# A change to a kernel

A Trainium2 kernel in raw Bass. Each change is traced through the code before it is run; then its result is given, and at the end why.

## The inputs

The reference program's inputs, by name, type and shape:

~~~text
x: float32 [64, 128, 128]
adj: float32 [64, 128, 128]
L0_gnn_att_w: float32 [256]
L0_gnn_att_b: float32 []
L1_gnn_W1: float32 [256, 128]
L1_gnn_b1: float32 [128]
L1_gnn_W2: float32 [128, 128]
L1_gnn_b2: float32 [128]
L1_gnn_gamma: float32 [128]
L1_gnn_beta: float32 [128]
~~~

## The kernel

This version passes the check below. Parts that the changes do not touch are left out, as marked.

~~~python
from contextlib import ExitStack
import concourse.bass as bass
from concourse import mybir
NB = 64
N = 128
D = 128
GB = 4
NG = NB // GB
W = GB * N
CH = 4
T = CH * 128
TILES = GB + 1
# ... lines 13 to 20 left out
ROW_STEPS, COL_STEPS, DENSE_ROW_STEPS = 28, 14, 8
# ... lines 22 to 31 left out
GROUP_STEPS = """loaded adj_loaded adjt_loaded xt_loaded xm2 lr sqx x2 x2m lpn pn pcl at1 at2 xcol lrc rowsb rowst_ps rowst d2 bj_ps
lg bjs esig esigc lse den nm denc lnn lnd ls lsc uu ucl l1 l2 qe q2e w0 dl w1 wt mm sw xmp sqm sws uqm lun un zz ez
ga tx hh bns bna vare lv rs x1s x1a x1t_ps x1t scan degs dega off offc mid rank vt bsq bdiff bad
held bc bm rbm rpn xmr mmr run th dec rd newton
fin1 fin2 fin3 fbns fbna fvare flv frs fout stored rows frows cols""".split()
# ... lines 37 to 39 left out
def two_graph_layers(nc, x_n, x_t, adj_n, adj_t, att_w, att_b, W1, b1, W2, b2, gamma, beta,
                     c_f32, c_fp16, c_sel, out, groups=NG):
    with ExitStack() as ctx:
        def sb(name, shape, dt=F32):
            return ctx.enter_context(nc.sbuf_tensor(name, shape, dt))
        sem = {n: ctx.enter_context(nc.semaphore(f"s_{n}"))
                                 for n in GROUP_STEPS + ["e_" + b for b in BATCH_STEPS] + ONCE_STEPS
                                 + ["dense_" + d for d in DENSE_STEPS]
                                 }
# ... lines 49 to 89 left out
        sqx, bjs, esig, lse, den, nm, lnn, lnd, ls, uw, ucl, l1, l2, qe, q2e, w0, dl, w1, wt = (
            sb(n, [128, W]) for n in "sqx bjs esig lse den nm lnn lnd ls uw ucl l1 l2 qe q2e w0 dl w1 wt".split())
# ... lines 92 to 107 left out
        lrs = sb("lrs", [128, 2 * GB])
        sws = sb("sws", [128, 2 * GB])
# ... lines 110 to 113 left out
        offc = sb("offc", [128, GB])
# ... lines 115 to 140 left out
        g_x1, g_x1t, g_hi, g_hj = xts[:, 0:128], xts[:, 128:256], xts[:, 256:384], xts[:, 384:512]
        g_h, g_z, g_sq, g_o = xm2[:, 0:128], xm2[:, 128:256], xm2[:, 256:384], xm2[:, 384:512]
        g_adj, g_adjt, g_rows, g_out = adjs[:, 0:128], adjt[:, 0:128], sqx[:, 0:128], fo[:, 0:128]
        g_ss, g_lv, g_r, g_w, g_deg, g_var, g_lv2, g_rs = (fbns[:, k:k + 1] for k in range(8))
        g_tiny = dict(vare=g_var, rs=g_rs, ra=fbns[:, 8:9], rb=fbns[:, 9:10], rsn=fbns[:, 10:11])
        g_bns, g_mv = bns[:, 0:6], mv[:, 0:2]
        banks = [ctx.enter_context(nc.psum_tensor(f"bank{k}", [128, 512], F32)) for k in range(8)]
        vg_ps, h_ps, y_ps = (b[:, :] for b in banks[0:3])
        o_ps, ie_ps, off_ps = banks[3][:, 0:128], banks[3][:, 128:128 + CH], banks[3][:, 136:136 + GB]
        lg_ps = banks[4][:, :]
        d2_ps = banks[5][:, :]
# ... lines 152 to 158 stand in the diff
            return t[:, bass.ds(b * width, width)]
        def cut(u):
            return slice(128 * u, 128 * (u + 1))
        def wide(a):
            return a.rearrange("p (b n) -> p b n", b=GB)
        def spread(col):
            return col.unsqueeze(2).to_broadcast([128, GB, 128])
        def settle(eng):
            eng.wait_ge(sem["ones"], 2)
        class Chain:
            def __init__(self, eng, sem_, steps):
# ... lines 170 to 186 left out
        def reuse(g, k):
            if first(g) and k < 3:
                return None
            return TILES * g + k - (5, 3, 3, 2, 2)[k] + 1
        def first(g):
            return isinstance(g, int) and g == 0
# ... lines 193 to 203 left out
        def _(sp):
# ... lines 205 to 224 left out
            def load_x(g):
                if not first(g):
                    sp.wait_ge(sem["d2"], g)
                    sp.wait_ge(sem["lr"], g)
# ... lines 229 to 253 left out
        def _(pool):
            tt = nc.gpsimd.tensor_tensor
            ones_c = ones_f[:, 0:GB]
            cols, rows = Chain(pool, sem["cols"], COL_STEPS), Chain(pool, sem["rows"], ROW_STEPS)
# ... lines 258 to 264 left out
            def rank_edges(g):
                settle(pool)
                pool.wait_ge(sem["scan"], g + 1)
                pool.wait_ge(sem["offc"], g + 1)
                if not first(g):
                    pool.wait_ge(sem["vt"], g)
                tt(wide(rank[:, :]), wide(scan[:, :]), spread(offc[:, :]), ALU.add).then_inc(sem["rank"], 1)
# ... lines 272 to 274 left out
            def weights(g):
# ... lines 276 to 291 left out
            def hold(g):
# ... lines 293 to 295 left out
                pool.wait_ge(sem["cols"], COL_STEPS * g + COL_STEPS)
# ... lines 297 to 300 left out
            def cols_1(g):
                cols.start(g)
# ... lines 303 to 308 left out
                cols(tt(vv[:, BB, :], c["bc"], ones_c, ALU.mult), wait=False)
                cols(tt(vv[:, X2, :], c["x2"], ones_c, ALU.mult), wait=False)
# ... lines 311 to 314 left out
                cols(tt(c["hbm"], c["bm"], half_c[:, :], ALU.mult))
                cols(tt(c["be"], c["hbm"], c["bc"], ALU.mult), wait=False)
            def cols_2(g):
                pool.wait_ge(sem["at1"], g + 1)
                pool.wait_ge(sem["at2"], g + 1)
                cols(tt(c["dat"], c["at1"], c["at2"], ALU.subtract))
                pool.wait_ge(sem["rpn"], g + 1)
                cols(tt(c["fac0"], c["dat"], c["rpn"], ALU.mult))
                cols(tt(c["fac"], c["fac0"], half_c[:, :], ALU.mult))
                pool.wait_ge(sem["lrc"], g + 1)
                cols(tt(vv[:, RR, :], lrs[:, 1:2 * GB:2], c["fac"], ALU.mult), wait=False)
                cols(tt(c["lcol"], lrs[:, 0:2 * GB:2], c["fac"], ALU.mult))
                cols(tt(vv[:, LL, :], c["lcol"], attb[:, :].to_broadcast([128, GB]), ALU.add))
            def split_rows(g):
# ... lines 329 to 331 left out
                cols(tt(rowsb[:, 0:ROWS], vals[:, :], ones_r, ALU.mult))
                cols(tt(q1[:, :], vals[:, :], rowsb[:, 0:ROWS], ALU.subtract))
                cols(tt(rowsb[:, ROWS:2 * ROWS], q1[:, :], ones_r, ALU.mult))
                cols(tt(q2[:, :], q1[:, :], rowsb[:, ROWS:2 * ROWS], ALU.subtract))
                tt(rowsb[:, 2 * ROWS:3 * ROWS], q2[:, :], ones_r, ALU.mult).then_inc(sem["rowsb"], 1)
                pool.wait_ge(sem["rowsb"], g + 1)
                cols.end()
            def rows_1(g):
                rows.start(g)
                pool.wait_ge(sem["held"], g + 1)
                pool.wait_ge(sem["sws"], g + 1)
                rows(tt(c["c1"], sws[:, 0:2 * GB:2], sws[:, 1:2 * GB:2], ALU.add))
# ... lines 344 to 392 left out
            def finish(g):
# ... lines 394 to 402 left out
                pool.wait_ge(sem["e_osb"], GB * g + GB)
# ... lines 404 to 408 left out
            def body(a, b, e, f):
                if b is not None:
                    hold(b)
                if a is not None:
                    cols_1(a)
                    cols_2(a)
                    split_rows(a)
                if b is not None:
                    rows_1(b)
                    rows_2(b)
                    rows_3(b)
                    rows_4(b)
                    h_part(b)
# ... lines 422 to 431 stand in the diff
        @block.scalar
        def _(act):
            fn = nc.scalar.activation
            nc.scalar.preload_act_table_set("natural_log_exp_and_others")
            act.wait_ge(sem["const"], 16 * 11)
            act.wait_ge(sem["ones"], 1)
            fn(selb[:, :], self_, ACT.Copy).then_inc(sem["selb"], 1)
            fn(identb[:, :], ident, ACT.Copy).then_inc(sem["selb"], 1)
            fn(colb[:, :], col_i1, ACT.Copy).then_inc(sem["selb"], 1)
            def l0_x(g):
                act.wait_ge(sem["xt_loaded"], 16 * g + 16)
                if not first(g):
                    act.wait_ge(sem["d2"], g)
                fn(xm2[:, :], xts[:, :], ACT.Copy, scale=-2.0).then_inc(sem["xm2"], 1)
                settle(act)
                act.wait_ge(sem["loaded"], 16 * g + 16)
# ... lines 448 to 458 stand in the diff
                act.wait_ge(sem["lpn"], g + 1)
                fn(c["pn"], c["lpn"], ACT.Exp, scale=0.5).then_inc(sem["pn"], 1)
            def l0_atanh(g):
                act.wait_ge(sem["pcl"], g + 1)
                fn(c["at1"], c["pcl"], ACT.Ln, bias=one1[:, :]).then_inc(sem["at1"], 1)
                fn(c["at2"], c["pcl"], ACT.Ln, bias=one1[:, :], scale=-1.0).then_inc(sem["at2"], 1)
            def l0_rows(g):
                act.wait_ge(sem["rowst_ps"], g + 1)
                if not first(g):
                    act.wait_ge(sem["d2"], g)
                    act.wait_ge(sem["bj_ps"], g)
                    act.wait_ge(sem["lg"], g)
                fn(rowst[:, :], rt_ps[0:PARTS * ROWS, :], ACT.Copy).then_inc(sem["rowst"], 1)
            def l0_bc(g):
                act.wait_ge(sem["bj_ps"], g + 1)
                if not first(g):
                    act.wait_ge(sem["den"], g)
                fn(bjs[:, :], bj_ps, ACT.Copy).then_inc(sem["bjs"], 1)
# ... lines 477 to 481 left out
            def l0_lse(g):
                act.wait_ge(sem["esigc"], g + 1)
                if not first(g):
                    act.wait_ge(sem["q2e"], g)
                fn(lse[:, :], esig[:, :], ACT.Ln, bias=one1[:, :]).then_inc(sem["lse"], 1)
            def l0_logs(g):
                act.wait_ge(sem["nm"], g + 1)
                fn(lnn[:, :], nm[:, :], ACT.Ln).then_inc(sem["lnn"], 1)
                act.wait_ge(sem["denc"], g + 1)
                fn(lnd[:, :], den[:, :], ACT.Ln).then_inc(sem["lnd"], 1)
# ... lines 492 to 500 left out
            def l0_w0(g):
                act.wait_ge(sem["q2e"], g + 1)
                if not first(g):
                    act.wait_ge(sem["wt"], g)
                fn(w0[:, :], q2e[:, :], ACT.Exp, scale=-1.0).then_inc(sem["w0"], 1)
            def l0_m(g):
                act.wait_ge(sem["sw"], g + 1)
                if not first(g):
                    act.wait_ge(sem["rows"], ROW_STEPS * g - ROW_STEPS + 1)
                fn(sws[:, :], sw_ps, ACT.Copy).then_inc(sem["sws"], 1)
                act.wait_ge(sem["xmp"], g + 1)
                if not first(g):
                    act.wait_ge(sem["mmr"], g)
                fn(sqm[:, :], m_ps, ACT.Square).then_inc(sem["sqm"], 1)
            def l0_un(g):
                act.wait_ge(sem["uqm"], g + 1)
                fn(c["lun"], c["uqm"], ACT.Ln).then_inc(sem["lun"], 1)
                act.wait_ge(sem["lun"], g + 1)
                fn(c["un"], c["lun"], ACT.Exp, scale=0.5).then_inc(sem["un"], 1)
            def l0_ez(g):
                act.wait_ge(sem["zz"], g + 1)
                fn(c["ez"], c["zz"], ACT.Exp, scale=2.0).then_inc(sem["ez"], 1)
# ... lines 523 to 527 left out
            def l0_x1t(g):
# ... lines 529 to 531 left out
                fn(x1t[:, :], lg_ps, ACT.Copy).then_inc(sem["x1t"], 1)
# ... lines 533 to 536 left out
            def split0(g, half):
                act.wait_ge(sem["e_tab"], 2 * g + half + 1)
                if not first(g):
                    act.wait_ge(sem["e_hps"], TILES * g)
                fn(tb[:, 2 * half:2 * half + 2, 0, :], tab_ps[half].rearrange("p (b k) -> p b k", b=2),
                   ACT.Copy).then_inc(sem["e_t0"], 1)
            def split1(g, half):
                act.wait_ge(sem["e_r1"], 2 * g + half + 1)
                fn(tb[:, 2 * half:2 * half + 2, 1, :], r1[:, half, :].rearrange("p (b k) -> p b k", b=2),
                   ACT.Copy).then_inc(sem["e_t1"], 1)
            def distance(g, k):
                q = TILES * g + k
# ... lines 549 to 560 left out
            def relu(g, k):
                q = TILES * g + k
                act.wait_ge(sem["e_hps"], q + 1)
                if not (first(g) and k == 0):
                    act.wait_ge(sem["e_yps"], q)
                fn(ht[:, :], h_ps, ACT.Relu, bias=b1c[:, :]).then_inc(sem["e_ht"], 1)
            def keep_y(g, k):
                q, s = TILES * g + k, slot(k)
                act.wait_ge(sem["e_yps"], q + 1)
                if reuse(g, k) is not None:
                    act.wait_ge(sem["e_ops"], GB * g if k == 0 else GB * g + k - 2)
                    act.wait_ge(sem["e_lnv"], reuse(g, k))
                fn(z[:, s, :], y_ps, ACT.Copy).then_inc(sem["e_z"], 1)
                if not (first(g) and k == 0):
                    act.wait_ge(sem["e_ss"], q)
                for n in range(CH):
                    last = fn(sq[:, cut(n)], y_ps[:, cut(n)], ACT.Square, accum_out=ss[:, s, n:n + 1])
                last.then_inc(sem["e_ss"], 1)
            def inv_std(g, k):
                q, s = TILES * g + k, slot(k)
                act.wait_ge(sem["e_ss"], q + 1)
                fn(lnv[:, s, :], ss[:, s, :], ACT.Ln, scale=1.0 / D, bias=eps1[:, :]).then_inc(sem["e_lnv"], 1)
                act.wait_ge(sem["e_lnv"], q + 1)
                if reuse(g, k) is not None:
                    act.wait_ge(sem["e_sit"], reuse(g, k))
                fn(rstd[:, s, :], lnv[:, s, :], ACT.Exp, scale=-0.5).then_inc(sem["e_rstd"], 1)
            def finish(g):
                act.wait_ge(sem["fvare"], g + 1)
                fn(f["lv"], f["vare"], ACT.Ln).then_inc(sem["flv"], 1)
                act.wait_ge(sem["flv"], g + 1)
                fn(f["rs"], f["lv"], ACT.Exp, scale=-0.5).then_inc(sem["frs"], 1)
            def store(g):
                act.wait_ge(sem["fout"], g + 1)
                act.dma_start(grp(out, g), fo[:, :]).then_inc(sem["stored"], 16)
# ... lines 595 to 673 stand in the diff
                with act.Fori(0, NB) as b:
                    act.wait_ge(sem["dense_loaded"], 32 * b + 32)
                    fn(g_x1, bt(x1_all, b), ACT.Copy).then_inc(sem["dense_x1"], 1)
                    act.wait_ge(sem["dense_x1t_ps"], b + 1)
                    fn(g_x1t, lg_ps[:, 0:128], ACT.Copy).then_inc(sem["dense_x1t"], 1)
                    act.wait_ge(sem["dense_hps"], b + 1)
                    fn(g_hi, h_ps[:, 0:128], ACT.Identity, bias=b1c[:, :]).then_inc(sem["dense_hidden_ready"], 1)
                    fn(g_hj, h_ps[:, 128:256], ACT.Copy).then_inc(sem["dense_hidden_ready"], 1)
                    with act.Fori(0, N) as i:
                        q = N * b + i
                        act.wait_ge(sem["dense_z"], q + 1)
# ... lines 685 to 691 left out
                        fn(g_o[:, bass.ds(i, 1)], o_ps[:, 0:1], ACT.Copy).then_inc(sem["dense_hidden_ready"], 1)
# ... lines 693 to 698 left out
        def _(dve):
            v = nc.vector
            tt, ts, stt = v.tensor_tensor, v.tensor_scalar, v.scalar_tensor_tensor
# ... lines 702 to 711 left out
            ts(w2s[:, :], w2s[:, :], -1.0 / D, None, ALU.mult).then_inc(sem["w2sum"], 1)
            dve.wait_ge(sem["b2c"], 1)
            ts(b2s[:, :], b2s[:, :], -1.0 / D, None, ALU.mult).then_inc(sem["b2c"], 1)
            dve.wait_ge(sem["w2sum"], 2)
            ts(w2c[:, :], w2[:, :], w2s[:, :], None, ALU.add).then_inc(sem["w2c"], 1)
            dve.wait_ge(sem["b2c"], 2)
            ts(b2c[:, :], b2b[:, :], b2s[:, :], None, ALU.add).then_inc(sem["b2c"], 1)
# ... lines 719 to 722 left out
            setup(ts(b2p[:, 0, :], b2c[:, :], 1.0, None, ALU.mult))
            setup(tt(b2r[:, :], b2c[:, :], b2p[:, 0, :], ALU.subtract))
            setup(ts(b2p[:, 1, :], b2r[:, :], 1.0, None, ALU.mult))
            setup(tt(b2p[:, 2, :], b2r[:, :], b2p[:, 1, :], ALU.subtract))
            setup(ts(b2k[:, :], b2p[:, 0, :], ident[:, 0:1], None, ALU.mult))
# ... lines 728 to 731 left out
            def x_sq(g):
                dve.wait_ge(sem["sqx"], g + 1)
                if not first(g):
                    dve.wait_ge(sem["held"], g)
                    dve.wait_ge(sem["cols"], COL_STEPS * g)
                v.tensor_reduce(c["x2"], wide(sqx[:, :]), AX_X, ALU.add).then_inc(sem["x2"], 1)
                dve.wait_ge(sem["x2"], g + 1)
                ts(c["x2m"], c["x2"], MIN_NORM, None, ALU.max).then_inc(sem["x2m"], 1)
                ts(c["bc"], c["x2"], -1.0, 1.0, ALU.mult, ALU.add).then_inc(sem["bc"], 1)
                dve.wait_ge(sem["bc"], g + 1)
                if not first(g):
                    dve.wait_ge(sem["rbm"], g)
                ts(c["bm"], c["bc"], MIN_NORM, None, ALU.max).then_inc(sem["bm"], 1)
            def reciprocals(g):
                dve.wait_ge(sem["bm"], g + 1)
                v.reciprocal(c["rbm"], c["bm"]).then_inc(sem["rbm"], 1)
# ... lines 748 to 753 stand in the diff
            def pairs_a(g):
                dve.wait_ge(sem["d2"], g + 1)
                if not first(g):
                    dve.wait_ge(sem["lnn"], g)
                    dve.wait_ge(sem["lnd"], g)
                ts(nm[:, :], d2_ps, TINY, None, ALU.max).then_inc(sem["nm"], 1)
                dve.wait_ge(sem["bjs"], g + 1)
                for u in range(GB):
                    last = stt(den[:, cut(u)], bjs[:, cut(u)], c["bc"][:, u:u + 1], d2_ps[:, cut(u)], ALU.mult, ALU.add)
                last.then_inc(sem["den"], 1)
                dve.wait_ge(sem["den"], g + 1)
                ts(den[:, :], den[:, :], MIN_NORM, None, ALU.max).then_inc(sem["denc"], 1)
            def pairs_b(g):
# ... lines 767 to 770 left out
                ts(ls[:, :], ls[:, :], LOG_MIN_NORM, None, ALU.max).then_inc(sem["lsc"], 1)
# ... lines 772 to 775 left out
            def clip_u(g):
# ... lines 777 to 780 left out
                ts(ucl[:, :], uw[:, :], CLIP, None, ALU.min).then_inc(sem["ucl"], 1)
            def dot_x(g):
                dve.wait_ge(sem["mm"], g + 1)
                tt(xmp[:, :], m_ps, grp(x_all, g), ALU.mult).then_inc(sem["xmp"], 1)
                dve.wait_ge(sem["xmp"], g + 1)
                if not first(g):
                    dve.wait_ge(sem["rows"], ROW_STEPS * g)
                v.tensor_reduce(c["xmr"], wide(xmp[:, :]), AX_X, ALU.add).then_inc(sem["xmr"], 1)
            def dot_m(g):
                dve.wait_ge(sem["sqm"], g + 1)
                v.tensor_reduce(c["mmr"], wide(sqm[:, :]), AX_X, ALU.add).then_inc(sem["mmr"], 1)
            def clip_uq(g):
                dve.wait_ge(sem["rows"], ROW_STEPS * g + UQ_STEP)
                ts(c["uqm"], c["uq"], MIN_NORM, None, ALU.max).then_inc(sem["uqm"], 1)
            def recip_un(g):
                dve.wait_ge(sem["un"], g + 1)
                v.reciprocal(c["run"], c["un"]).then_inc(sem["run"], 1)
            def tanh(g):
                dve.wait_ge(sem["ez"], g + 1)
                ts(c["e1"], c["ez"], 1.0, None, ALU.add).then_inc(sem["th"], 1)
                dve.wait_ge(sem["th"], 3 * g + 1)
                v.reciprocal(c["re"], c["e1"]).then_inc(sem["th"], 1)
                dve.wait_ge(sem["th"], 3 * g + 2)
                ts(c["th"], c["re"], -2.0, 1.0, ALU.mult, ALU.add).then_inc(sem["th"], 1)
            def recip_de(g):
                dve.wait_ge(sem["rows"], ROW_STEPS * g + DE_STEP)
                ts(c["dec"], c["de"], MIN_NORM, None, ALU.max).then_inc(sem["dec"], 1)
                dve.wait_ge(sem["dec"], g + 1)
                v.reciprocal(c["rd"], c["dec"]).then_inc(sem["rd"], 1)
# ... lines 810 to 814 left out
            def norm0_a(g):
# ... lines 816 to 830 left out
                ts(c["vare"], mv[:, 1:2 * GB:2], LN_EPS, None, ALU.add).then_inc(sem["vare"], 1)
            def norm0_b(g):
                rows.start(g)
                dve.wait_ge(sem["rs"], g + 1)
                newton(c, rows)
                if not first(g):
                    dve.wait_ge(sem["x1t_ps"], g)
                    dve.wait_ge(sem["x1a"], g)
                for u in range(GB):
                    last = ts(x1s[:, cut(u)], hh[:, cut(u)], mv[:, 2 * u:2 * u + 1], c["rsn"][:, u:u + 1],
                              ALU.subtract, ALU.mult)
                last.then_inc(sem["x1s"], 1)
            def ranks_a(g):
# ... lines 844 to 850 left out
                ts(c["dg"], scan[:, 127:W:128], 1.0, None, ALU.mult).then_inc(sem["degs"], 1)
                dve.wait_ge(sem["degs"], g + 1)
                ts(bt(deg_all, g, GB), c["dg"], 1.0, None, ALU.mult).then_inc(sem["dega"], 1)
                ts(bt(half_all, g, GB), c["dg"], 0.5, -0.5, ALU.mult, ALU.add).then_inc(sem["dega"], 1)
            def ranks_b(g):
                dve.wait_ge(sem["off"], g + 1)
                if not first(g):
                    dve.wait_ge(sem["rank"], g)
                    dve.wait_ge(sem["mid"], g)
                ts(offc[:, :], off_ps, 1.0, None, ALU.mult).then_inc(sem["offc"], 1)
                dve.wait_ge(sem["offc"], g + 1)
                dve.wait_ge(sem["dega"], 2 * g + 2)
                tt(bt(mid_all, g, GB), offc[:, :], bt(half_all, g, GB), ALU.add).then_inc(sem["mid"], 1)
            def split_r1(g, half):
                dve.wait_ge(sem["e_t0"], 2 * g + half + 1)
                if not first(g):
                    dve.wait_ge(sem["e_t1"], 2 * g)
                    dve.wait_ge(sem["e_t2b"], 2 * g)
                tt(r1[:, half, :].rearrange("p (b k) -> p b k", b=2), tab_ps[half].rearrange("p (b k) -> p b k", b=2),
                   tb[:, 2 * half:2 * half + 2, 0, :], ALU.subtract).then_inc(sem["e_r1"], 1)
# ... lines 871 to 874 left out
            def row_hot(g, k):
                q, s = TILES * g + k, slot(k)
                dve.wait_ge(sem["e_absd"], q + 1)
                if reuse(g, k) is not None:
                    dve.wait_ge(sem["e_hps"], reuse(g, k))
                    dve.wait_ge(sem["e_ie"], reuse(g, k))
                if k == 0:
                    for u in range(GB):
                        last = ts(si[:, s, cut(u)], absd[:, cut(u)], bt(half_all, GB * g + u, 1), None, ALU.is_le)
                else:
                    last = ts(si[:, s, :], absd[:, :], bt(half_all, GB * g + k - 1, 1), None, ALU.is_le)
                last.then_inc(sem["e_si"], 1)
            def col_hot(g, k):
                q, s = TILES * g + k, slot(k)
                dve.wait_ge(sem["e_vg"], q + 1)
                if reuse(g, k) is not None:
                    dve.wait_ge(sem["e_hps"], reuse(g, k))
                tt(sj[:, s, :], vg_ps, rank_tail if k == 0 else rank_main, ALU.is_equal).then_inc(sem["e_sj"], 1)
            def ie_copy(g, k):
                q, s = TILES * g + k, slot(k)
# ... lines 895 to 897 left out
                ts(ies[:, s, :], ie_ps, 1.0, None, ALU.mult).then_inc(sem["e_ies"], 1)
            def row_hot_t(g, k):
                q, s = TILES * g + k, slot(k)
                dve.wait_ge(sem["e_rstd"], q + 1)
                dve.wait_ge(sem["e_ies"], q + 1)
                if reuse(g, k) is not None:
                    dve.wait_ge(sem["e_ops"], GB * g if k == 0 else GB * g + k - 1 - (0, 2, 2, 2, 2)[k] + 1)
                for n in range(CH):
                    last = ts(sit[:, s, cut(n)], iota_i1, ies[:, s, n:n + 1], rstd[:, s, n:n + 1],
                              ALU.is_equal, ALU.mult)
                last.then_inc(sem["e_sit"], 1)
            def gamma_out(g, u):
                dve.wait_ge(sem["e_ops"], GB * g + u + 1)
                if not first(g):
                    dve.wait_ge(sem["fin2"], g)
                tt(osb[:, cut(u)], o_ps, gab[:, :], ALU.mult).then_inc(sem["e_osb"], 1)
            def finish_a(g):
# ... lines 915 to 923 left out
                dve.wait_ge(sem["fbna"], g + 1)
                ts(f["vare"], fmv[:, 1:2 * GB:2], LN_EPS, None, ALU.add).then_inc(sem["fvare"], 1)
            def finish_b(g):
                frows.start(g)
                dve.wait_ge(sem["frs"], g + 1)
                newton(f, frows)
                if not first(g):
                    dve.wait_ge(sem["stored"], 16 * g)
                for u in range(GB):
                    last = ts(fo[:, cut(u)], fin1[:, cut(u)], fmv[:, 2 * u:2 * u + 1], f["rsn"][:, u:u + 1],
# ... lines 934 to 1014 stand in the diff
            dve.wait_ge(sem["nall"], 2)
            ts(okn[:, 0:GB * groups], y_ps[:, 0:GB * groups], float(CAP), None, ALU.is_le).then_inc(sem["okn"], 1)
            ts(fl[:, 1:2], y_ps[:, 128:129], 0.0, None, ALU.is_le).then_inc(sem["okn"], 1)
            dve.wait_ge(sem["okn"], 2)
            v.tensor_reduce(fl[:, 2:3], okn[:, 0:GB * groups], AX_X, ALU.min).then_inc(sem["okn"], 1)
            dve.wait_ge(sem["okn"], 3)
            tt(fl[:, 3:4], fl[:, 1:2], fl[:, 2:3], ALU.mult).then_inc(sem["flagf"], 1)
            dve.wait_ge(sem["flagf"], 1)
            dve.wait_ge(sem["e_osb"], GB * groups)
            ts(flagi[:, :], fl[:, 3:4], -1.0, 1.0, ALU.mult, ALU.add).then_inc(sem["flag"], 1)
            def dense():
                drows = Chain(dve, sem["dense_rows"], DENSE_ROW_STEPS)
                with dve.Fori(0, NB) as b:
                    with dve.Fori(0, N) as i:
# ... lines 1029 to 1031 left out
                        ts(g_h, g_hj, g_hi[:, bass.ds(i, 1)], 0.0, ALU.add, ALU.max).then_inc(sem["dense_h"], 1)
# ... lines 1033 to 1048 left out
                    dve.wait_ge(sem["dense_rows"], drows.base + drows.k)
                    ts(g_var, g_mv[:, 1:2], LN_EPS, None, ALU.add).then_inc(sem["dense_var"], 1)
                    dve.wait_ge(sem["dense_rs"], b + 1)
                    newton(g_tiny, drows)
                    dve.wait_ge(sem["dense_stored"], 16 * b + 16)
                    ts(g_out, g_rows, g_mv[:, 0:1], g_tiny["rsn"], ALU.subtract, ALU.mult).then_inc(sem["dense_out"], 1)
            where_dense(dve, dense)
        @block.tensor
        def _(pe):
            mm = nc.tensor.matmul
            pe.wait_ge(sem["const"], 16 * 11)
# ... lines 1060 to 1075 stand in the diff
                for u in range(GB):
                    last = mm(bj_ps[:, cut(u)], selv[:, BB, u, :], rowst[:, :], start=True, stop=True)
                last.then_inc(sem["bj_ps"], 1)
                if not first(g):
                    pe.wait_ge(sem["esig"], g)
                if not (isinstance(g, int) and g < 2):
                    pe.wait_ge(sem["e_r1"], 2 * g - 2)
                for u in range(GB):
                    mm(lg_ps[:, cut(u)], rowst[:, :], selv[:, RR, u, :], start=True, stop=False)
                    last = mm(lg_ps[:, cut(u)], selv[:, LL, u, :], rowst[:, :], start=False, stop=True)
                last.then_inc(sem["lg"], 1)
            def gram(g):
                pe.wait_ge(sem["xm2"], g + 1)
                if not first(g):
                    pe.wait_ge(sem["nm"], g)
                    pe.wait_ge(sem["den"], g)
                for u in range(GB):
                    d2 = d2_ps[:, cut(u)]
                    mm(d2, xts[:, cut(u)], xm2[:, cut(u)], start=True, stop=False)
                    mm(d2, rowst[:, :], selv[:, X2, u, :], start=False, stop=False)
                    last = mm(d2, selv[:, X2, u, :], rowst[:, :], start=False, stop=True)
                last.then_inc(sem["d2"], 1)
            def with_x(g):
# ... lines 1099 to 1101 left out
                pe.wait_ge(sem["bjs"], g + 1)
                pe.wait_ge(sem["xcol"], g + 1)
                for u in range(GB):
                    last = mm(sw_ps[:, 2 * u:2 * u + 2], wt[:, cut(u)], onex2[:, 2 * u:2 * u + 2], start=True, stop=True)
                last.then_inc(sem["sw"], 1)
                for u in range(GB):
                    last = mm(m_ps[:, cut(u)], wt[:, cut(u)], bt(x_all, GB * g + u), start=True, stop=True)
                last.then_inc(sem["mm"], 1)
            def turn_x1(g, a):
                pe.wait_ge(sem["x1s"], g + 1)
                pe.wait_ge(sem["esig"], groups if a is None else a + 1)
                if not first(g):
                    pe.wait_ge(sem["e_r1"], 2 * g)
# ... lines 1115 to 1127 stand in the diff
                if half == 1:
                    pe.wait_ge(sem["hh"], g + 1)
                for u in range(2):
                    last = mm(tab_ps[half][:, 256 * u:256 * u + 256], x1t[:, cut(2 * half + u)], w1c[:, :], start=True, stop=True)
                last.then_inc(sem["e_tab"], 1)
            def row_ranks(g, k):
                q, s = TILES * g + k, slot(k)
                pe.wait_ge(sem["e_si"], q + 1)
                pe.wait_ge(sem["vt"], g + 1)
                if not (first(g) and k == 0):
                    pe.wait_ge(sem["e_sj"], q)
# ... lines 1139 to 1144 left out
            def row_numbers(g, k, a):
                q, s = TILES * g + k, slot(k)
                pe.wait_ge(sem["e_si"], q + 1)
                pe.wait_ge(sem["offc"], groups if a is None else a + 1)
                if not (first(g) and k == 0):
                    pe.wait_ge(sem["e_ies"], q)
                if k > 3:
                    pe.wait_ge(sem["e_osb"], GB * g + k - 3)
                elif not first(g):
                    pe.wait_ge(sem["e_osb"], GB * g)
# ... lines 1155 to 1157 left out
            def gather(g, k):
                q, s = TILES * g + k, slot(k)
# ... lines 1160 to 1170 left out
            def second(g, k):
                q = TILES * g + k
                pe.wait_ge(sem["e_ht"], q + 1)
                if not (first(g) and k == 0):
                    pe.wait_ge(sem["e_z"], q)
                    pe.wait_ge(sem["e_ss"], q)
                for n in range(CH):
                    mm(y_ps[:, cut(n)], onesb[:, :], b2k[0:PARTS, :], start=True, stop=False)
                    last = mm(y_ps[:, cut(n)], ht[:, cut(n)], w2c[:, :], start=False, stop=True)
                last.then_inc(sem["e_yps"], 1)
            def add_rows(g, k):
                q, s = TILES * g + k, slot(k)
                pe.wait_ge(sem["e_sit"], q + 1)
                pe.wait_ge(sem["e_z"], q + 1)
                pe.wait_ge(sem["e_ies"], TILES * g + min(k + 2, TILES - 1) + 1)
                if not (first(g) and k == 1):
                    pe.wait_ge(sem["e_osb"], GB * g + k - 1)
                mm(o_ps, sit[:, 0, cut(k - 1)], z[:, 0, cut(k - 1)], start=True, stop=False)
                for n in range(CH):
# ... lines 1190 to 1240 stand in the diff
                if b is not None:
                    row_ranks(b, 0)
                if e is not None:
                    add_rows(e, 4)
            run_groups(pe, body)
            pe.wait_ge(sem["dega"], 2 * groups)
            pe.wait_ge(sem["badr"], 1)
            mm(y_ps[:, 0:GB * groups], ones_f, deg_all[:, 0:GB * groups], start=True, stop=True).then_inc(sem["nall"], 1)
            mm(y_ps[:, 128:129], ones_f, fl[:, 0:1], start=True, stop=True).then_inc(sem["nall"], 1)
            def dense():
                with pe.Fori(0, NB) as b:
# ... lines 1252 to 1305 left out
~~~

## The check

Each version is built for the chip and then run in the instruction-level simulator with its race detector on. The run must end, and the outputs must be finite and agree with the reference within bounds. A version can fail by a data race, a semaphore race, a deadlock, NaN or inf, wrong values, a read of memory that it has not written, or a refusal by the build. The simulator fills memory that was never written with NaN and refuses most reads of bytes that still belong to an earlier tile.

## Change 1, to the kernel above

~~~diff
--- before.py
+++ after.py
@@ -152,7 +152,8 @@
         m_ps = banks[7][:, :]
         tab_ps = [banks[4][:, :], banks[7][:, :]]
         bj_ps = banks[6][:, :]
-        lr_ps, rt_ps, sw_ps = banks[6][:, 0:8], banks[6][:, 64:128].bitcast(BF16), banks[6][:, 128:136]
+        lr_ps = banks[3][:, 144:152]
+        rt_ps, sw_ps = banks[6][:, 64:128].bitcast(BF16), banks[6][:, 128:136]
         def grp(t, g, width=W):
             return t[:, bass.ds(g * width, width)]
         def bt(t, b, width=128):
@@ -422,10 +423,9 @@
                 if a is not None:
                     rank_edges(a)
                     badness(a)
+                    weights(a)
                 if b is not None:
                     keep_x1(b)
-                if a is not None:
-                    weights(a)
                 if e is not None:
                     finish(e)
             run_groups(pool, body)
@@ -448,11 +448,6 @@
                 if not first(g):
                     act.wait_ge(sem["x2"], g)
                 fn(sqx[:, :], grp(x_all, g), ACT.Square).then_inc(sem["sqx"], 1)
-            def l0_lr(g):
-                act.wait_ge(sem["lr"], g + 1)
-                if not first(g):
-                    act.wait_ge(sem["cols"], COL_STEPS * g)
-                fn(lrs[:, :], lr_ps, ACT.Copy).then_inc(sem["lrc"], 1)
             def l0_norm(g):
                 act.wait_ge(sem["x2m"], g + 1)
                 fn(c["lpn"], c["x2m"], ACT.Ln).then_inc(sem["lpn"], 1)
@@ -595,79 +590,80 @@
             def body(a, b, e, f):
                 if a is not None:
                     l0_x(a)
-                if b is not None:
-                    l0_m(b)
+                if e is not None:
+                    relu(e, 0)
                 if a is not None:
                     l0_norm(a)
-                    l0_lr(a)
-                if e is not None:
-                    relu(e, 0)
+                if e is not None:
+                    distance(e, 2)
                 if a is not None:
                     l0_atanh(a)
-                if e is not None:
-                    distance(e, 2)
-                if b is not None:
-                    l0_un(b)
                 if e is not None:
                     keep_y(e, 0)
                     inv_std(e, 0)
                 if b is not None:
-                    l0_ez(b)
+                    l0_m(b)
+                if e is not None:
+                    relu(e, 1)
                 if a is not None:
                     l0_rows(a)
                 if e is not None:
-                    relu(e, 1)
                     distance(e, 3)
-                if a is not None:
-                    l0_bc(a)
-                if e is not None:
                     keep_y(e, 1)
                     inv_std(e, 1)
+                if b is not None:
+                    l0_un(b)
+                if a is not None:
+                    l0_bc(a)
+                if e is not None:
+                    relu(e, 2)
+                if b is not None:
+                    l0_ez(b)
+                if e is not None:
+                    distance(e, 4)
                 if a is not None:
                     l0_esig(a)
+                if e is not None:
+                    keep_y(e, 2)
+                    inv_std(e, 2)
                 if f is not None:
                     finish(f)
-                if e is not None:
-                    relu(e, 2)
-                    distance(e, 4)
+                if a is not None:
+                    l0_lse(a)
+                if e is not None:
+                    relu(e, 3)
+                if a is not None:
+                    l0_logs(a)
+                if e is not None:
+                    keep_y(e, 3)
+                    inv_std(e, 3)
                 if b is not None:
                     l0_rs(b)
-                if a is not None:
-                    l0_lse(a)
-                if e is not None:
-                    keep_y(e, 2)
-                    inv_std(e, 2)
-                if a is not None:
-                    l0_logs(a)
                 if f is not None:
                     store(f)
-                if e is not None:
-                    relu(e, 3)
                 if a is not None:
                     l0_u(a)
+                if e is not None:
+                    relu(e, 4)
                 if b is not None:
                     l0_x1t(b)
-                if e is not None:
-                    keep_y(e, 3)
-                    inv_std(e, 3)
                 if a is not None:
                     l0_at(a)
                 if e is not None:
-                    relu(e, 4)
+                    keep_y(e, 4)
+                    inv_std(e, 4)
                 if b is not None:
                     split0(b, 0)
                     distance(b, 0)
                     split1(b, 0)
-                if e is not None:
-                    keep_y(e, 4)
-                    inv_std(e, 4)
+                if a is not None:
+                    l0_w0(a)
                 if b is not None:
                     split0(b, 1)
                     distance(b, 1)
                     split1(b, 1)
                 if a is not None:
                     bad(a)
-                    l0_w0(a)
             run_groups(act, body)
             act.wait_ge(sem["stored"], 16 * groups)
             def dense():
@@ -748,6 +744,11 @@
                 dve.wait_ge(sem["pn"], g + 1)
                 ts(c["pcl"], c["pn"], CLIP, None, ALU.min).then_inc(sem["pcl"], 1)
                 v.reciprocal(c["rpn"], c["pn"]).then_inc(sem["rpn"], 1)
+            def keep_lr(g):
+                dve.wait_ge(sem["lr"], g + 1)
+                if not first(g):
+                    dve.wait_ge(sem["cols"], COL_STEPS * g)
+                ts(lrs[:, :], lr_ps, 1.0, None, ALU.mult).then_inc(sem["lrc"], 1)
             def clip_esig(g):
                 dve.wait_ge(sem["esig"], g + 1)
                 ts(esig[:, :], esig[:, :], SIG_MAX, None, ALU.min).then_inc(sem["esigc"], 1)
@@ -934,81 +935,81 @@
                               ALU.subtract, ALU.mult)
                 last.then_inc(sem["fout"], 1)
             def body(a, b, e, f):
-                if b is not None:
-                    dot_x(b)
                 if a is not None:
                     ranks_a(a)
+                    keep_lr(a)
+                if e is not None:
+                    col_hot(e, 1)
+                if a is not None:
                     x_sq(a)
-                if b is not None:
-                    dot_m(b)
-                if a is not None:
+                if e is not None:
+                    row_hot(e, 2)
+                if a is not None:
+                    ranks_b(a)
                     reciprocals(a)
-                    ranks_b(a)
                 if e is not None:
                     ie_copy(e, 0)
                     ie_copy(e, 1)
-                    col_hot(e, 1)
-                if b is not None:
-                    clip_uq(b)
-                if e is not None:
-                    row_hot(e, 2)
-                if b is not None:
-                    recip_un(b)
-                if f is not None:
-                    finish_a(f)
-                if b is not None:
-                    tanh(b)
+                if b is not None:
+                    dot_x(b)
                 if e is not None:
                     row_hot_t(e, 0)
                     ie_copy(e, 2)
                     col_hot(e, 2)
                     row_hot(e, 3)
-                if a is not None:
-                    clip_esig(a)
-                if b is not None:
-                    recip_de(b)
+                if b is not None:
+                    dot_m(b)
                 if f is not None:
-                    finish_b(f)
+                    finish_a(f)
+                if b is not None:
+                    clip_uq(b)
                 if e is not None:
                     row_hot_t(e, 1)
+                if b is not None:
+                    recip_un(b)
+                    tanh(b)
+                if e is not None:
                     ie_copy(e, 3)
                     col_hot(e, 3)
                     row_hot(e, 4)
-                if b is not None:
-                    norm0_a(b)
-                if a is not None:
-                    pairs_a(a)
+                if f is not None:
+                    finish_b(f)
+                if a is not None:
+                    clip_esig(a)
                 if e is not None:
                     gamma_out(e, 0)
                     row_hot_t(e, 2)
-                if b is not None:
-                    norm0_b(b)
-                if e is not None:
                     ie_copy(e, 4)
                     col_hot(e, 4)
                 if a is not None:
+                    pairs_a(a)
+                if b is not None:
+                    recip_de(b)
+                if a is not None:
                     pairs_b(a)
+                if b is not None:
+                    norm0_a(b)
                 if e is not None:
                     gamma_out(e, 1)
                     row_hot_t(e, 3)
                 if a is not None:
                     clip_u(a)
                 if b is not None:
+                    norm0_b(b)
+                if e is not None:
+                    gamma_out(e, 2)
+                    row_hot_t(e, 4)
+                if b is not None:
                     split_r1(b, 0)
                     split_t2(b, 0)
+                    split_r1(b, 1)
                     row_hot(b, 0)
-                if e is not None:
-                    gamma_out(e, 2)
-                if b is not None:
-                    split_r1(b, 1)
-                if e is not None:
-                    row_hot_t(e, 4)
-                if b is not None:
                     split_t2(b, 1)
+                if e is not None:
+                    gamma_out(e, 3)
+                if b is not None:
                     col_hot(b, 0)
                     row_hot(b, 1)
-                if e is not None:
-                    gamma_out(e, 3)
             run_groups(dve, body)
             dve.wait_ge(sem["bad"], groups)
             v.tensor_reduce(fl[:, 0:1], bad_all[:, 0:groups], AX_X, ALU.add).then_inc(sem["badr"], 1)
@@ -1060,16 +1061,22 @@
             pe.wait_ge(sem["selb"], 3)
             pe.wait_ge(sem["w2c"], 1)
             pe.wait_ge(sem["b2c"], 10)
-            def logits_raw(g):
+            def logits_raw(g, e):
                 pe.wait_ge(sem["xt_loaded"], 16 * g + 16)
                 if not first(g):
-                    pe.wait_ge(sem["sws"], g)
+                    pe.wait_ge(sem["offc"], g)
+                    pe.wait_ge(sem["lrc"], g)
+                if e is not None and not first(e):
+                    pe.wait_ge(sem["e_ies"], TILES * e)
+                    pe.wait_ge(sem["e_osb"], GB * e)
                 for u in range(GB):
                     last = mm(lr_ps[:, 2 * u:2 * u + 2], xts[:, cut(u)], wlr[:, :], start=True, stop=True)
                 last.then_inc(sem["lr"], 1)
             def turn_rows(g):
                 pe.wait_ge(sem["rowsb"], g + 1)
-                pe.wait_ge(sem["lrc"], g + 1)
+                if not first(g):
+                    pe.wait_ge(sem["sws"], g)
+                    pe.wait_ge(sem["bjs"], g)
                 nc.tensor.transpose(rt_ps, rowsb[:, :], identb[:, :]).then_inc(sem["rowst_ps"], 1)
             def spread_rows(g):
                 pe.wait_ge(sem["rowst"], g + 1)
@@ -1115,13 +1122,9 @@
                 for u in range(GB):
                     last = nc.tensor.transpose(lg_ps[:, cut(u)], x1s[:, cut(u)], ident)
                 last.then_inc(sem["x1t_ps"], 1)
-            def offsets(g, e):
+            def offsets(g):
                 pe.wait_ge(sem["degs"], g + 1)
-                if not first(g):
-                    pe.wait_ge(sem["offc"], g)
-                if e is not None and not first(e):
-                    pe.wait_ge(sem["e_ies"], TILES * e)
-                    pe.wait_ge(sem["e_osb"], GB * e)
+                pe.wait_ge(sem["lrc"], g + 1)
                 mm(off_ps, tri, c["dg"], start=True, stop=True).then_inc(sem["off"], 1)
             def tables(g, half):
                 pe.wait_ge(sem["x1t"], g + 1)
@@ -1190,51 +1193,53 @@
                     last = mm(o_ps, sit[:, s, cut(n)], z[:, s, cut(n)], start=False, stop=(n == CH - 1))
                 last.then_inc(sem["e_ops"], 1)
             def body(a, b, e, f):
-                if b is not None:
-                    with_x(b)
-                if a is not None:
-                    logits_raw(a)
-                    offsets(a, e)
+                if a is not None:
+                    logits_raw(a, e)
                 if e is not None:
                     gather(e, 0)
                     row_ranks(e, 1)
+                if a is not None:
+                    offsets(a)
+                if e is not None:
                     row_numbers(e, 0, a)
+                    second(e, 0)
+                if b is not None:
+                    with_x(b)
+                if e is not None:
                     row_numbers(e, 1, a)
-                    second(e, 0)
-                if a is not None:
-                    turn_rows(a)
                 if e is not None:
                     gather(e, 1)
                     row_ranks(e, 2)
                     row_numbers(e, 2, a)
                 if a is not None:
+                    turn_rows(a)
+                if e is not None:
+                    second(e, 1)
+                if a is not None:
                     spread_rows(a)
-                if e is not None:
-                    second(e, 1)
-                if a is not None:
-                    gram(a)
                 if e is not None:
                     gather(e, 2)
                     row_ranks(e, 3)
                     row_numbers(e, 3, a)
+                if a is not None:
+                    gram(a)
+                if e is not None:
                     second(e, 2)
                     add_rows(e, 1)
                 if e is not None:
                     gather(e, 3)
                     row_ranks(e, 4)
                     row_numbers(e, 4, a)
-                if b is not None:
-                    turn_x1(b, a)
-                if e is not None:
                     second(e, 3)
                     add_rows(e, 2)
                 if e is not None:
                     gather(e, 4)
                 if b is not None:
+                    turn_x1(b, a)
+                if e is not None:
+                    second(e, 4)
+                if b is not None:
                     tables(b, 0)
-                if e is not None:
-                    second(e, 4)
-                if b is not None:
                     tables(b, 1)
                 if e is not None:
                     add_rows(e, 3)
~~~

### Trace

**Step 1. Hunks in order.**
- PSUM names: `lr_ps` moves from bank 6 columns 0:8 to bank 3 columns 144:152.
- Pool body: `weights(a)` moves ahead of `keep_x1(b)`.
- ACT: `l0_lr` is removed, and the body is reordered.
- DVE: `keep_lr` is added (`lr`, `cols`, `lrc`, `lrs`), and the body is reordered.
- PE: `logits_raw(g, e)` waits on `offc`, `lrc`, `e_ies` and `e_osb`. `turn_rows` trades `lrc` for `sws` and `bjs`. `offsets(g)` keeps `degs` and adds `lrc`. The body is reordered.

**Step 2. Space and operand legality.** Bank 3 now holds `o_ps` 0:128, `ie_ps` 128:132, `off_ps` 136:140 and `lr_ps` 144:152. These are disjoint and end below 512. The new reader is `ts(lrs[:, :], lr_ps, 1.0, None, ALU.mult)`: one PSUM input, 8 fp32 columns, into `lrs` of 2*GB = 8 columns. VectorE may read PSUM, and the output is in SBUF. Legal.

**Step 3. Group lag.** `spread_rows` waits `e_r1` for 2*g - 2, the two halves of group g-2, done in the preceding body. So a = g, b = g-1, e = g-2, f = g-3. The lines of `run_groups` are left out.

**Step 4. Can PE write `lr_ps` while DVE reads bank 3?** The PSUM page of the Trainium skill makes the bank and quadrant the collision unit, so disjoint columns do not help. The last trailing reads of a body are `offc`, `ie_copy` and `gamma_out`.
- a=0: nothing has touched the bank.
- a=1: `offc >= 1` and `lrc >= 1` cover the two reads of group 0.
- a=2, e=0: no `ie` or `o` traffic has occurred yet.
- a=3, e=1: `e_ies >= 5` covers all five copies of group 0, `e_osb >= 4` all four outputs.
- a=15, e=13: 65 and 52, likewise complete.

Every earlier DVE read of the bank is finished.

**Step 5. After the logits write.** `keep_lr` waits `lr >= g+1`. The next PE write to bank 3 is `offsets`, which waits `lrc >= g+1`. Then `row_numbers(e,0,a)` waits `offc >= a+1`, so the `off_ps` read is over. In drain bodies with a None it waits `offc >= groups`. No ACT access of bank 3 occurs in the group phase, so DVE against ACT cannot arise there.

**Step 6. Does a `start=True` spoil an open accumulation?** The PSUM page says such a matmul clears bits across the whole bank. The only multi-matmul group in bank 3 is `add_rows`, issued contiguously within one function. `logits_raw` and `offsets` lie outside it, and PE completes matmuls in program order. Values stand.

**Step 7. Bank 6 with `with_x(b)` before `turn_rows(a)`.** `with_x(b)` writes `sw_ps` after `bjs >= b+1`. `l0_m(b)` reads it and raises `sws` to b+1 = g. `turn_rows(a)` waits `sws >= g` and `bjs >= g`: for a=1 that is 1 and 1; for a=15, 15 and 15. `l0_rows` reads after `rowst_ps`, and `spread_rows` overwrites after `rowst >= g+1`. `lr_ps` no longer lives here. The removed `lrc` wait protected the old bank's reader. No gap in bank 6.

**Step 8. `lrs` reuse.** `keep_lr` waits `cols >= 14*g`. `cols_2(g-1)`, the reader, ends within that count. `cols_2(g)` waits `lrc >= g+1` before reading. For a=1 this is 14. `load_x` still waits `lr >= g` and `d2 >= g`, so `xts` is safe.

**Step 9. Is there a cycle at the head of the body?** DVE runs `ranks_a`, `keep_lr`; PE first runs `logits_raw`, whose waits are all on earlier bodies. `gather(e,0)` and `row_ranks(e,1)` feed `relu(e,0)` and `col_hot(e,1)`. `x_sq(a)` needs `sqx` and `held >= g`, from ACT's and Pool's first blocks. `l0_norm` gets `x2m`, then `distance(e,2)` frees `row_hot(e,2)`. `ranks_b` needs `off`, issued after `row_ranks(e,1)`. `reciprocals` frees `l0_atanh`. `second(e,0)` frees `keep_y(e,0)`. `with_x(b)` precedes `row_numbers(e,1)`, which frees `ie_copy(e,1)`, then `dot_x(b)` and ACT's `xmp` wait. It advances.

**Step 10. Middle.** `row_hot(e,3)` needs `distance(e,3)`, behind `l0_rows(a)`, behind `turn_rows(a)`, which needs `rowsb` (Pool, from `at1`, `lrc`) and `sws`. None needs `row_hot(e,3)`. `clip_uq` needs Pool rows fed by `dot_x` and `dot_m`, both issued earlier. `tanh` needs `l0_ez`, behind `l0_bc` and `relu(e,2)`; PE reaches `gather(e,2)` with `e_sj` for k=2 raised. `row_hot(e,4)` gets `distance(e,4)` after that. `finish_b(f)` needs `frs`, behind `keep_y(e,2)`, fed by `second(e,2)`. `add_rows(e,1)` needs `e_ies` through tile 3, which `ie_copy(e,3)` supplies before `gamma_out(e,0)`. `row_numbers(e,4)` waits `e_osb >= 4e+1`, given by `gamma_out(e,0)` ahead of `ie_copy(e,4)`.

**Step 11. Tail.** `l0_logs` needs `pairs_a`, issued before `recip_de`. `norm0_a` precedes `clip_u`, which needs `l0_u`, behind `l0_rs`: `vare` is already raised. `norm0_b` frees `turn_x1`; `relu(e,4)` precedes `l0_x1t`, and `gather(e,4)` precedes `turn_x1`. `second(e,4)` frees `keep_y(e,4)`. `gamma_out(e,2)` needs `add_rows(e,3)`, behind `tables(b,1)`, whose printed waits are `x1t` and `hh`, both available. Does `split_r1(b,1)` before `row_hot(b,0)` block? It needs `split0(b,1)`, behind `l0_w0(a)`, behind `q2e` from `weights(a)`. With `weights(a)` now ahead of `keep_x1(b)`, that depends only on blocks already released. `gamma_out(e,3)` before `col_hot(b,0)` needs `add_rows(e,4)`, behind `row_ranks(b,0)`; that needs `e_si` from `row_hot(b,0)` and `e_sj >= 5b` from `col_hot(e,4)`. Both are earlier. No printed cycle.

**Step 12. Hidden part of Pool.** `badness(a)` precedes `weights(a)` while ACT's `bad(a)` now follows `l0_w0(a)`. A Pool wait on this group's `bad` inside `badness` would close a cycle; those lines are left out. The ordering of the names `bsq bdiff bad` has `bad` last, the ACT product, but that does not prove the missing waits.

**Step 13. Reuse after moves.** `weights(a)` overwrites `wt`, which `with_x(b)` reads. `rows_1(b)` on Pool waits `sws`, raised after `sw`; a later row step uses the `mm` result through `xmr`, before `h_part(b)`. Both readers are over. `w0` is guarded by `wt >= g`, `x1s` by `x1a >= g`. `split_r1` and `split_t2` keep their relative DVE order. Bank 7 readers remain ordered: `l0_m` squares after `xmp`, `split_r1` follows `e_t0`. Bank 4: `tables` waits `x1t`.

**Step 14. Weighing.** The riskiest new access is the `lr_ps` write in the shared bank 3; `e_ies >= TILES * e`, `e_osb >= GB * e`, `offc` and `lrc` close it before, and `lrc` in `offsets` closes it after. What remains is hidden waits that might make the reorder deadlock. The forecast is a pass.

Verdict before the run: it passes the check (chance of passing: 86 in 100).

### Result

The version passed the check.

## Why change 1 passed

A near version deadlocked:

~~~text
DeadlockException: Deadlock detected!
simulate(): machine quiescent with 27 timeline(s) still parked — deadlock:
  core 0 I-115: parked on SemWait { wait: SyncWait { sync_type: semaphore, id: 172, ant_name: Some("s_vt"), wait_mode: sem_ge_reg, wait_value: None, wait_reg: Some("SP_tmp_108") }, receive_overhead_ns: 0 }
  core 0 I-1411: parked on SemWait { wait: SyncWait { sync_type: semaphore, id: 124, ant_name: Some("s_esigc"), wait_mode: sem_ge_imm, wait_value: Some(4), wait_reg: None }, receive_overhead_ns: 4 }
[cut]
~~~

From that version to this one:

~~~diff
--- before.py
+++ after.py
@@ -627,8 +627,8 @@
                     keep_y(e, 2)
                     inv_std(e, 2)
-                if a is not None:
-                    l0_lse(a)
                 if f is not None:
                     finish(f)
+                if a is not None:
+                    l0_lse(a)
                 if e is not None:
                     relu(e, 3)
~~~

The reorder is most fragile where ACT and DVE exchange groups `a` and `f`. DVE now runs `finish_b(f)` before `clip_esig(a)`. `finish_b(f)` waits `frs`, which only ACT's `finish(f)` raises, and `l0_lse(a)` waits `esigc`, which only `clip_esig(a)` raises. In the passing body ACT issues `finish(f)` before `l0_lse(a)`, after `inv_std(e, 2)`. So `frs` arrives, `finish_b(f)` ends, `clip_esig(a)` raises `esigc`, and ACT goes on.

The near version had `l0_lse(a)` before `finish(f)`. ACT then waits for `esigc`, DVE for `frs`, and neither can move. The message has I-1411 parked on `s_esigc` at 4, the wait of `l0_lse` with g = 3. With f three groups behind, that is the first body in which `a` and `f` = 0 are both present, so the cycle closes on its first possible trip. The DVE side of the pair lies in the cut part of the message, but the printed code fixes it: with ACT parked ahead of `finish(f)`, `frs` cannot rise, so DVE cannot get past `finish_b(f)` to `clip_esig(a)`. I-115 on `s_vt` is likely a downstream wait. The rule comes from the code: each engine's body runs its waits in the written order.

The bank 3 move holds by `offc`, `lrc`, `e_ies` and `e_osb` in `logits_raw`, and `lrc` in `offsets`.

On a chip. No chip run of this version is shown, and a pass in the simulator leaves that open.

The trace in hindsight. The forecast was right, but no step tested the pair that mattered. Step 10 came closest: "`finish_b(f)` needs `frs`, behind `keep_y(e,2)`". It did not add that `clip_esig(a)` sits behind `finish_b(f)`, nor that `l0_lse(a)` must come after `finish(f)`. Steps 4, 5 and 7 closed the bank risks; their counts 5, 4, 65 and 52 recount correctly.

Step 9 overstates in "whose waits are all on earlier bodies": `logits_raw` also waits `xt_loaded` at 16 * g + 16, the load for the current group, and the place of that load in the SP body is not printed.

Steps 11 to 13 rested partly on left-out lines, in `weights`, `badness` and the later row steps. The pass settles step 12's doubt about a hidden cycle for this run.

To carry over. When per-engine bodies are reordered, pair each block that waits on another engine with its producer's place in that engine's body, including pairs from different pipelined groups such as `finish` against `l0_lse`, starting at the first body where all groups are present.
